# A change to a kernel

A Trainium2 kernel in raw Bass. Each change is traced through the code before it is run; then its result is given, and at the end why.

## The inputs

From the reference program:

~~~python
kernel_name = 'mk_prb_d1_jaxref_r8_6bd542'
~~~

The reference program's inputs, by name, type and shape:

~~~text
L0_attn_x: float32 [8, 512, 128]
L0_attn_delta: float32 [128, 2, 1]
L0_attn_alpha: float32 [128, 2, 1]
L0_attn_beta: float32 [128, 2, 1]
L0_attn_gamma: float32 [128, 2]
L0_attn_omega: float32 [128]
L0_ffn_Wg: float32 [4, 128, 4]
L0_ffn_bg: float32 [4, 4]
L0_ffn_W1: float32 [4, 128, 512]
L0_ffn_b1: float32 [4, 512]
L0_ffn_W2: float32 [4, 512, 128]
L0_ffn_b2: float32 [4, 128]
~~~

## The kernel

This version passes the check below. Parts that the changes do not touch are left out, as marked.

~~~python
from contextlib import ExitStack
from collections import namedtuple
import concourse.bass as bass
from concourse import mybir
F32 = mybir.dt.float32
F32R = mybir.dt.float32r
BF16 = mybir.dt.bfloat16
I32 = mybir.dt.int32
ALU = mybir.AluOpType
ACT = mybir.ActivationFunctionType
AX_X = mybir.AxisListType.X
P = 128
E = 4
R = 4
FC = 4
BLK = 512
HALF = 256
TILES = 4
GROUPS = 2
NB = 4
NT = NB * TILES
GT = NB * BLK
CLASSES = 6
EXTRAS = 5
# ... lines 25 to 41 left out
PHASES = [(0, 0), (1, 0), (0, 1), (1, 1), (0, 2), (1, 2), (0, 3), (1, 3)]
LAST = len(PHASES) - 1
FINAL_PHASES = (LAST - 1, LAST)
PAIRS = [(0, 1), (0, 2), (0, 3), (1, 3), (2, 3), (1, 2)]
SORTED_JOBS = "F0 F1 F2 F3 X0 X1 F4 X2 X3 X4 F5 F6 F7".split()
LAST_JOBS = "F0 F1 F2 F3 X0 X1 X2 X3 X4 F4 F5 F6 F7".split()
Job = namedtuple("Job", "p g kind i b e n turn")
def job_list():
    jobs, first = [], []
    for p, (g, r) in enumerate(PHASES):
        first.append(len(jobs))
        if p == 0:
            jobs += [Job(p, g, "D", i, i // E, i % E, BLK, i) for i in range(NB * E)]
        else:
            for turn, name in enumerate(LAST_JOBS if p == LAST else SORTED_JOBS):
                full, i = name[0] == "F", int(name[1])
                jobs.append(Job(p, g, name[0], i, i // 2 if full else None, None, BLK if full else HALF, turn))
    return jobs, first
JOBS, FIRST = job_list()
DENSE = FIRST[1]
NJ = len(JOBS)
STEPS = FC * NJ
def block_done(p, b):
    return 1 + max(j for j, job in enumerate(JOBS) if job.p == p and (job.kind == "X" or job.b == b))
# ... lines 66 to 116 stand in the diff
        if gate.key[:-1] == name[:-1] and gate.key[-1] <= name[-1] < gate.key[-1] + gate.nb:
            return n
# ... lines 119 to 140 stand in the diff
FIRST_NUMBER = 9
IN_TURN = (0, 1, 6, 7, 2, 3, 4, 5)
TABLE_STEPS = 7
def ema_and_routed_ffn_kernel(nc, x, delta, alpha, beta, gamma, omega, Wg, bg, W1, b1, W2, b2, out):
    B, T, H = x.shape
    F = W1.shape[2]
    N = delta.shape[1]
    EMA_SCALE = (1.0 / N) ** 0.5
    ROWS = E * FC + E + 1
    assert (B, T, H, F, N) == (GROUPS * NB, BLK, P, FC * P, 2)
# ... lines 151 to 153 left out
    with ExitStack() as ctx:
# ... lines 155 to 162 left out
        state = [sb(f"state{g}", [P, GT]) for g in range(GROUPS)]
        cur_hi = [sb(f"cur_hi{g}", [P, GT], F32R) for g in range(GROUPS)]
        cur_lo = [sb(f"cur_lo{g}", [P, GT], F32R) for g in range(GROUPS)]
        rows = [sb(f"rows{g}", [P, NT, RW]) for g in range(GROUPS)]
        sorted_rows = [nc.dram_tensor(f"sorted_rows{g}", [GT, RW], F32, kind="Internal").ap() for g in range(GROUPS)]
        job_c_dram = nc.dram_tensor("job_c_dram", [BHE, JCW], F32, kind="Internal").ap()
        gate_rows = [nc.dram_tensor(f"gate_rows{g}", [ZERO_GATE + HALF], F32, kind="Internal").ap()
                     for g in range(GROUPS)]
        w_all = sb("w_all", [P, E, 4 * F], F32R)
        w_job = sb("w_job", [P, WR, 4 * F], F32R)
        b_all = sb("b_all", [P, E, FC + 1])
        b_job = sb("b_job", [P, WR, FC + 1])
# ... lines 175 to 185 left out
        lg = sb("lg", [P, NT, E])
        top1 = sb("top1", [P, NT])
        beats = sb("beats", [P, NT, E, E])
        ties = sb("ties", [P, NT, E, E])
        rank = sb("rank", [P, NT, E])
        half_sel = sb("half_sel", [P, NT, E])
        below = sb("below", [P, NT, E])
        below_sel = sb("below_sel", [P, NT, E])
        gap = sb("gap", [P, NT])
        gate_arg = sb("gate_arg", [P, NT, E])
        gate_tanh = sb("gate_tanh", [P, NT, E])
        gate_T = sb("gate_T", [NT, BLK])
        member = sb("member", [P, CLASSES, NT], BF16)
        so_far = sb("so_far", [P, CLASSES, NT], BF16)
        restart = sb("restart", [P, CLASSES, NT])
# ... lines 201 to 206 left out
        place = sb("place", [P, CLASSES, NT])
        position = sb("position", [P, NT])
        position_i = [sb(f"position_i{g}", [P, NT], I32) for g in range(GROUPS)]
        ident_i = [sb(f"ident_i{g}", [P, NT], I32) for g in range(GROUPS)]
# ... lines 211 to 219 left out
        pick = sb("pick", [BHE, EXTRAS], BF16)
# ... lines 221 to 230 left out
        ema_in = sb("ema_in", [P, 4, N])
        ema_e = sb("ema_e", [P, 2, N])
        ema_s = sb("ema_s", [P, 2, N])
        ema_pa = sb("ema_pa", [P, N])
        ema_q = sb("ema_q", [P, N])
        ema_c = sb("ema_c", [P, 3, N])
        omega_half = sb("omega_half", [P, 1])
        zeros = weighted[0:1, TR - 1, 0:HALF]
        ema = sb("ema", [P, N, T])
# ... lines 240 to 246 left out
        misc = ps("misc", [P, BLK])
        logit_ps = [misc[:, g * NT * 2 * E:(g + 1) * NT * 2 * E].rearrange("p (t s e) -> p t s e", s=2, e=E)
                    for g in range(GROUPS)]
        rank_ps = misc[:, 256:256 + CLASSES * NT]
# ... lines 251 to 254 left out
        omega_col = cols[:, E * FC + E:ROWS]
# ... lines 256 to 270 left out
        x_stored = [sem(f"x_stored{g}") for g in range(GROUPS)]
# ... lines 272 to 275 left out
        consts = sem("consts")
# ... lines 277 to 282 left out
        side_psum = sem("side_psum")
        cols_ready = sem("cols_ready")
# ... lines 285 to 306 left out
        gate_step = sem("gate_step")
# ... lines 308 to 310 left out
        gate_ready = sem("gate_ready")
# ... lines 312 to 330 left out
        def tiles_of(b, nb=1):
            return slice(b * TILES, (b + nb) * TILES)
        def w1(job, c):
            w = w_all[:, job.e] if job.kind == "D" else w_job[:, slot(job)]
            return w[:, c * P:(c + 1) * P], w[:, F + c * P:F + (c + 1) * P]
        def w2(job, c):
            w = w_all[:, job.e] if job.kind == "D" else w_job[:, slot(job)]
            return w[:, 2 * F + c * P:2 * F + (c + 1) * P], w[:, 3 * F + c * P:3 * F + (c + 1) * P]
        def slot(job):
            return (FIRST[job.p] + job.turn - DENSE) % WR
        def uses(j):
            return (j - DENSE) // WR + 1
        def hi_count(s, on_dve):
            return sum(hi_on_dve(n) == on_dve for n in range(s + 1))
        def where(name):
# ... lines 346 to 353 stand in the diff
        @block.sync
        def _(sp):
            def load_w2(e):
                sp.dma_start(w2_raw[:, e].rearrange("p (c h) -> p c h", h=H),
                             W2[e].rearrange("(c p) h -> p c h", p=P)).then_inc(w2_in[e], 16)
            sp.dma_start(x_tok[:, 0:TILES, :], x_v[:, 0]).then_inc(x_in[0], 16)
            load_w2(0)
            sp.dma_start(x_tok[:, tiles_of(1), :], x_v[:, 1]).then_inc(x_in[1], 16)
            for e in range(1, E):
# ... lines 363 to 373 left out
            def job_weights(j):
                job = JOBS[j]
                n = (j - DENSE) % WR
                if j == FIRST[job.p]:
                    sp.wait_ge(table_ready, 3 * job.p)
                k = job.i if job.kind == "F" else 8 + job.i
# ... lines 380 to 383 left out
                if j >= DENSE + WR:
                    sp.wait_ge(z_full, FC * (j - WR + 1))
# ... lines 386 to 397 left out
            def gates_out(name):
                n = G_EVENTS.index(name)
                b0, nb = (name[2], 1) if name[1] == 0 else (0, NB)
                sp.wait_ge(spare_free, T_TURN[name] + 1)
                for b in range(b0, b0 + nb):
                    k = (b - b0) * TILES
                    sp.dma_start(gate_rows[PHASES[name[1]][0]][b * E * BLK:(b + 1) * E * BLK]
# ... lines 405 to 407 left out
            def broadcast_gate(j):
                job = JOBS[j]
                wait(sp, combined, j - GR + 1)
                if job.kind == "D":
                    start = (job.b * E + job.e) * BLK
                elif job.kind == "F":
# ... lines 414 to 416 left out
                src = gate_rows[job.g][start:start + BLK] if job.kind == "D" else gate_rows[job.g][bass.ds(start, job.n)]
                sp.dma_start(gate_bc[:, j % GR, 0:job.n], src.partition_broadcast(P)).then_inc(gate_bc_in[j % GR], 16)
            def store_x(b):
                sp.wait_ge(spare_free, T_TURN["A", b] + 1)
                sp.dma_start(out_v[b], x_tok[:, tiles_of(b), :]).then_inc(x_stored[b // NB], 16)
            sp.wait_ge(consts, 5)
            for g in range(GROUPS):
# ... lines 424 to 426 left out
            for j in range(NJ + 1):
                if DENSE <= j < NJ:
                    job_weights(j)
                if j > 0:
                    job = JOBS[j - 1]
                    if job.kind == "D" and job.e == 0:
                        gates_out(("G", 0, job.b))
                    if job.kind == "F" and job.i == 0:
                        gates_out(("G", job.p, 0))
                    broadcast_gate(j - 1)
                for b in range(B):
                    if j == T_AT["A", b] // FC + 3:
                        store_x(b)
        @block.gpsimd
        def _(pool):
# ... lines 442 to 467 left out
            def row_parts():
                pool.wait_ge(w_lo, 2 * E)
                for g in range(GROUPS):
                    pool.iota(ident_i[g][:], pattern=[[P, NT]], base=g * GT, channel_multiplier=1
# ... lines 472 to 476 left out
            def sort_consts():
# ... lines 478 to 489 left out
                pool.tensor_scalar(number_f[:], ident[0:BHE, 0:BHE], float(FIRST_NUMBER), 1.0, ALU.mult,
                                   ALU.add).then_inc(table_consts, 1)
                pool.wait_ge(table_consts, 8)
                pool.tensor_tensor(number_m[:], number_f[:], before_f[0:BHE, 0:BHE], ALU.add).then_inc(table_consts, 1)
# ... lines 494 to 498 left out
            def job_consts():
# ... lines 500 to 521 left out
                for c, pair in enumerate(PAIRS):
                    for i, e in enumerate(pair):
# ... lines 524 to 535 left out
            def ln_apply(b):
                pool.wait_ge(rstd_step, RSQRT_STEPS * (3 if b >= 4 else 4))
                for t in range(TILES):
                    n = b * TILES + t
                    ins = pool.tensor_scalar(rows[b // NB][:, n % NT, 0:H], x_tok[:, n, :], mv[:, n, 0:1],
                                             rstd[:, n:n + 1], ALU.subtract, ALU.mult)
                ins.then_inc(xn_ready, 1)
            def state_copy(b):
                pool.wait_ge(spare_free, T_TURN["N", b] + 1)
                pool.tensor_copy(state[0][:, block_cols(b)], xn_T[:, block_cols(b)]).then_inc(state_copied, 1)
            def split_lo(name):
                g, b = where(name)
                src = xn_T[:, name[1] * BLK:(name[1] + 1) * BLK] if name[0] == "N" else state[g][:, block_cols(b)]
                pool.wait_ge(cur_hi_ready, S_TURN[name] + 1)
# ... lines 550 to 552 left out
            def add(j):
                job = JOBS[j]
                if job.kind == "X":
# ... lines 556 to 563 left out
                if job.kind == "D":
                    pool.wait_ge(state_copied, job.b + 1)
                pool.tensor_tensor(state[job.g][:, cols_at], state[job.g][:, cols_at], weighted[:, j % TR, 0:job.n],
                                   ALU.add).then_inc(added, 1)
            def scatter(p, t):
                g = PHASES[p][0]
                if t == 0:
                    pool.wait_ge(position_ready, p)
                    pool.wait_ge(gate_ready, SORT_GATE[p] + 1)
# ... lines 573 to 579 left out
            def load_sorted(p):
                g = PHASES[p][0]
                pool.wait_ge(scattered, 16 * NT * p)
# ... lines 583 to 586 left out
            def gather(p, t):
                g = PHASES[p][0]
                if t == 0:
                    pool.wait_ge(ident_ready, p - FINAL_PHASES[0] + 1)
                    pool.wait_ge(x_stored[g], 16 * NB)
                pool.indirect_dma_start(x_tok[:, g * NT + t, :], None, out_rows[0:(g + 1) * GT],
                                        bass.IndirectOffsetOnAxis(ap=ident_i[g][:, t:t + 1], axis=0)).then_inc(x_gathered[t // TILES], 16)
            def finish(p, b):
                g = PHASES[p][0]
                pool.wait_ge(spare_free, T_TURN["P", p, b] + 1)
                for t in range(b * TILES, (b + 1) * TILES):
                    pool.indirect_dma_start(out_rows[0:(g + 1) * GT], bass.IndirectOffsetOnAxis(ap=ident_i[g][:, t:t + 1], axis=0),
                                            x_tok[:, g * NT + t, :], None).then_inc(out_done, 16)
# ... lines 600 to 603 left out
            for s in range(STEPS):
                j, c = divmod(s, FC)
                if c == 2 and j > 0:
                    add(j - 1)
# ... lines 608 to 617 left out
                for name, when in S_AT.items():
                    if when == s:
                        if name[0] == "N" and name[1] < NB:
                            state_copy(name[1])
                        split_lo(name)
                for p in SORT_GATE:
                    for t in range(NT):
                        if SCATTER_AT[p][t] == s:
                            scatter(p, t)
                    if LOAD_AT[p] == s:
                        load_sorted(p)
                for p in FINAL_PHASES:
                    for t in range(NT):
# ... lines 631 to 641 stand in the diff
        def _(act):
            act.dma_start(w1_raw[:, 0], W1[0]).then_inc(w1_in[0], 16)
            for n, v in enumerate((delta, alpha)):
                act.dma_start(ema_in[:, n, :], v.rearrange("d n o -> d (n o)")).then_inc(ema_coef_in, 16)
            act.dma_start(side[0:E * FC, :], b1.rearrange("e (c p) -> (e c) p", p=P)).then_inc(side_in, 16)
            act.dma_start(side[E * FC:E * FC + E, :], b2).then_inc(side_in, 16)
            act.dma_start(side[E * FC + E:ROWS, :], omega.rearrange("(o p) -> o p", o=1)).then_inc(side_in, 16)
            def split_weights_hi(e):
                act.wait_ge(w1_in[e], 16)
                nc.scalar.copy(w_all[:, e, 0:F], w1_raw[:, e]).then_inc(w_hi, 1)
                act.wait_ge(w2_in[e], 16)
                nc.scalar.copy(w_all[:, e, 2 * F:3 * F], w2_raw[:, e]).then_inc(w_hi, 1)
            def from_spare(name):
                act.wait_ge(spare_full, T_TURN[name] + 1)
                if name == ("N", 0):
                    act.wait_ge(cur_ready, 1)
                g, b = where(name)
                if name[0] == "N":
                    dst = xn_T[:, name[1] * BLK:(name[1] + 1) * BLK]
                    src = spare[:]
                elif name[0] == "I":
                    if name == ("I", 1, 0):
                        act.wait_ge(job_c_out, 16)
                    dst, src = state[g][:, block_cols(b)], spare[:]
                elif name[0] == "G":
                    n = G_EVENTS.index(name)
                    wait(act, gate_rows_out, 16 * gate_stores(n - 1))
                    nt = TILES if name[1] == 0 else NT
# ... lines 670 to 673 left out
                nc.scalar.copy(dst, src).then_inc(spare_free, 1)
# ... lines 675 to 680 left out
            nc.scalar.copy(cols[:], misc[:, 0:ROWS]).then_inc(cols_ready, 1)
            split_weights_hi(1)
            from_spare(("N", 0))
            act.wait_ge(cols_ready, 1)
            nc.scalar.copy(b_all[:, :, 0:FC], cols[:, 0:E * FC].rearrange("p (e c) -> p e c", c=FC)).then_inc(b_ready, 1)
            nc.scalar.copy(b_all[:, :, FC:FC + 1].rearrange("p e o -> p (e o)"),
                           cols[:, E * FC:E * FC + E]).then_inc(b_ready, 1)
            act.wait_ge(b_ready, 2)
            def gate_tanh_of(n):
                gate = GATES[n]
                act.wait_ge(gate_arg_done, n + 1)
                nc.scalar.activation(gate_tanh[:, tiles_of(gate.b0, gate.nb), :],
                                     gate_arg[:, tiles_of(gate.b0, gate.nb), :], ACT.Tanh).then_inc(tanh_done, 1)
# ... lines 694 to 696 left out
            for s in range(STEPS):
                    j, c = divmod(s, FC)
                    job = JOBS[j]
                    zs = z[:, s % ZR, 0:job.n]
                    if c == 0 and job.kind != "D":
                        act.wait_ge(job_b_in[slot(job)], 16 * uses(j))
                    bias = b_all[:, job.e, c:c + 1] if job.kind == "D" else b_job[:, slot(job), c:c + 1]
                    act.wait_ge(z_full, s + 1)
                    nc.scalar.activation(zs, zs, ACT.Gelu_apprx_tanh, bias=bias).then_inc(gelu_done, 1)
                    if not hi_on_dve(s):
                        act.wait_ge(gelu_done, s + 1)
# ... lines 708 to 718 stand in the diff
                            attention_tanh(batch)
        @block.vector
        def _(dve):
            def ln_stats(b):
                n0 = b * TILES
                for t in range(n0, n0 + TILES):
                    ins = dve.bn_stats(bn[:, t, :], x_tok[:, t, :])
                ins.then_inc(stats, 1)
                dve.wait_ge(stats, 2 * IN_TURN[b] + 1)
                for t in range(n0, n0 + TILES):
                    ins = dve.bn_aggr(mv[:, t, :], bn[:, t, :])
                ins.then_inc(stats, 1)
            def ln_rsqrt(k, b0, nb):
                here = tiles_of(b0, nb)
                n0 = RSQRT_STEPS * k
                dve.wait_ge(stats, 2 * (IN_TURN[b0] + nb))
                dve.tensor_scalar(var_eps[:, here], mv[:, here, 1], LN_EPS, None, ALU.add).then_inc(rstd_step, 1)
# ... lines 736 to 739 left out
                dve.tensor_scalar(rstd[:, here].bitcast(I32), half_bits[:, here], -1.0, float(RSQRT_MAGIC),
                                  ALU.mult, ALU.add).then_inc(rstd_step, 1)
                for i in range(NEWTON):
# ... lines 743 to 750 left out
                    dve.scalar_tensor_tensor(out=rstd[:, here], in0=newton[:, here], scalar=1.5, in1=rstd[:, here],
                                             op0=ALU.add, op1=ALU.mult).then_inc(rstd_step, 1)
# ... lines 753 to 777 left out
            def ema_coefficients():
                dve.wait_ge(ema_exp, 1)
                dve.wait_ge(ema_out_in, 32)
                dve.tensor_scalar(ema_s[:], ema_e[:], 1.0, None, ALU.add).then_inc(ema_chain, 1)
# ... lines 782 to 785 left out
                dve.wait_ge(ema_chain, 3)
                dve.tensor_scalar(ema_q[:], ema_pa[:], -1.0, 1.0, ALU.mult, ALU.add).then_inc(q_ready, 1)
                dve.tensor_tensor(ema_c[:, 0, :], ema_e[:, 0, :], ema_in[:, 2, :], ALU.mult).then_inc(ema_chain, 1)
                dve.tensor_scalar(ema_c[:, 1, :], ema_in[:, 3, :], EMA_SCALE, 0.5, ALU.mult,
                                  ALU.mult).then_inc(ema_chain, 1)
                dve.wait_ge(ema_chain, 5)
                dve.tensor_tensor(ema_c[:, 2, :], ema_c[:, 0, :], ema_c[:, 1, :], ALU.mult).then_inc(ema_chain, 1)
                dve.wait_ge(cols_ready, 1)
                dve.tensor_scalar(omega_half[:], omega_col, 0.5, None, ALU.mult).then_inc(ema_chain, 1)
            def misc_written(kind, key):
# ... lines 796 to 802 stand in the diff
                mine = lg[:, here, :].unsqueeze(3).broadcast_to([P, nt, E, E])
                other = lg[:, here, :].unsqueeze(2).broadcast_to([P, nt, E, E])
                if part == 0:
                    misc_written("gates", n)
                    bias = bg_bc[:, r:r + 1, :].broadcast_to([P, nt, E])
                    dve.tensor_tensor(lg[:, here, :], logit_ps[g][:, here, 0, :], bias, ALU.add).then_inc(gate_step, 1)
                    dve.wait_ge(gate_step, g0 + 1)
                    dve.tensor_tensor(lg[:, here, :], logit_ps[g][:, here, 1, :], lg[:, here, :],
                                      ALU.add).then_inc(logits_taken, 1)
                if part == 1:
# ... lines 813 to 819 left out
                if part == 2:
                    dve.wait_ge(gate_step, g0 + 5)
                    dve.tensor_tensor(beats[:, here], beats[:, here], ties[:, here], ALU.add).then_inc(gate_step, 1)
                    dve.wait_ge(gate_step, g0 + 6)
                    dve.tensor_reduce(rank[:, here, :], beats[:, here], AX_X, ALU.add).then_inc(gate_step, 1)
# ... lines 825 to 828 left out
                    dve.tensor_scalar(half_sel[:, here, :], rank[:, here, :], 2.0, 0.5, ALU.is_lt,
                                      ALU.mult).then_inc(gate_step, 1)
                if part == 3:
                    dve.wait_ge(gate_step, g0 + 9)
                    dve.tensor_tensor(below_sel[:, here, :], below[:, here, :], half_sel[:, here, :],
                                      ALU.mult).then_inc(gate_step, 1)
                    dve.wait_ge(gate_step, g0 + 10)
                    dve.tensor_reduce(gap[:, here], below_sel[:, here, :], AX_X, ALU.add).then_inc(gap_done, 1)
                    dve.wait_ge(gap_done, n + 1)
                    dve.tensor_tensor(gate_arg[:, here, :], below[:, here, :],
# ... lines 839 to 845 stand in the diff
                dve.wait_ge(tanh_done, n + 1)
                dve.scalar_tensor_tensor(out=rows[g][:, here, GATE_COL:GATE_COL + E], in0=gate_tanh[:, here, :],
                                         scalar=1.0, in1=half_sel[:, here, :], op0=ALU.add,
                                         op1=ALU.mult).then_inc(gate_ready, 1)
            def classes(n):
                here = tiles_of(GATES[n].b0, GATES[n].nb)
                nt = GATES[n].nb * TILES
                def chosen(e0, e1):
                    return half_sel[:, here, e0:e1].rearrange("p t e -> p e t")
# ... lines 855 to 860 left out
            def count_members(p):
# ... lines 862 to 864 left out
                dve.tensor_tensor_scan(so_far[:].rearrange("p c t -> p (c t)"), restart[:].rearrange("p c t -> p (c t)"),
                                       member[:].rearrange("p c t -> p (c t)"), 0.0, ALU.mult,
                                       ALU.add).then_inc(member_ready, 1)
            def positions(p, part):
                n0 = 4 * (p - 1)
                if part == 0:
                    misc_written("places", p)
                    dve.tensor_tensor_scan(ends[:], six[:], total_ps, 0.0, ALU.mult, ALU.add).then_inc(rank_step, 1)
# ... lines 873 to 875 left out
                    dve.tensor_tensor(place[:], rank_ps.rearrange("p (c t) -> p c t", c=CLASSES),
                                      starts[:].unsqueeze(2).broadcast_to([P, CLASSES, NT]),
                                      ALU.add).then_inc(rank_taken, 1)
                if part == 1:
                    dve.wait_ge(rank_taken, p)
                    dve.tensor_tensor(place[:], place[:], member[:], ALU.mult).then_inc(rank_step, 1)
                    dve.wait_ge(rank_step, n0 + 3)
                    dve.tensor_reduce(position[:], place[:].rearrange("p c t -> p t c"), AX_X,
                                      ALU.add).then_inc(rank_step, 1)
                    dve.wait_ge(rank_step, n0 + 4)
                    dve.tensor_copy(position_i[PHASES[p][0]][:], position[:]).then_inc(position_ready, 1)
            def job_part(name):
                return job_c[:, JC[name][0]:JC[name][1]].rearrange("p (k c) -> p k c", c=CLASSES)
            def table(p, part):
                n0 = TABLE_STEPS * (p - 1)
                if part == 0:
# ... lines 892 to 901 left out
                if part == 1:
# ... lines 903 to 907 left out
                if part == 2:
                    misc_written("pick", p)
                    dve.tensor_tensor(pick[:], job_c[:, JC["number"][0]:JC["number"][1]],
                                      order_ps.broadcast_to([BHE, EXTRAS]), ALU.is_equal).then_inc(picked, 1)
                if part == 3:
                    misc_written("table", p)
# ... lines 914 to 916 left out
                    dve.tensor_scalar(here[:, 18:23], jobs_ps[:, 18:23], float(HALF), float(ZERO_GATE), ALU.mult,
                                      ALU.add).then_inc(table_ready, 1)
                    dve.scalar_tensor_tensor(out=here[:, 23:31], in0=jobs_ps[:, 0:8], scalar=float(BLK), in1=gate_row[:],
                                             op0=ALU.mult, op1=ALU.add).then_inc(table_ready, 1)
            def idents(p):
                g = PHASES[p][0]
# ... lines 923 to 926 left out
            def split_hi(name):
                g, b = where(name)
                src = xn_T[:, name[1] * BLK:(name[1] + 1) * BLK] if name[0] == "N" else state[g][:, block_cols(b)]
# ... lines 930 to 934 left out
            def combine(j):
                job = JOBS[j]
                b2_col = b_all[:, job.e, FC:FC + 1] if job.kind == "D" else b_job[:, slot(job), FC:FC + 1]
                if j == 0:
                    dve.wait_ge(b_ready, 2)
                if job.kind != "D":
# ... lines 941 to 944 left out
                dve.scalar_tensor_tensor(out=weighted[:, j % TR, 0:job.n], in0=y[:, j % YR, 0:job.n], scalar=b2_col,
                                         in1=gate_bc[:, j % GR, 0:job.n], op0=ALU.add,
                                         op1=ALU.mult).then_inc(combined, 1)
            def attention(c, part):
                s0 = EMA_STEPS * c
                here = xn_T[:, c * BLK:(c + 1) * BLK]
                if part in (0, 1):
# ... lines 952 to 954 left out
                    dve.tensor_tensor_scan(ema[:, part, :], ema_q[:, part:part + 1].broadcast_to([P, T]), here, 0.0,
                                           ALU.mult, ALU.add).then_inc(ema_step, 1)
                if part == 2:
# ... lines 958 to 960 left out
                if part in (3, 4):
                    n = part - 3
                    dve.wait_ge(ema_step, s0 + 3 + n)
                    dve.scalar_tensor_tensor(out=pre[:], in0=ema[:, n, :], scalar=ema_c[:, 2, n:n + 1], in1=pre[:],
                                             op0=ALU.mult, op1=ALU.add).then_inc(ema_step, 1)
                if part == 5:
                    dve.wait_ge(pre_tanh_done, c + 1)
                    if c >= 1:
                        dve.wait_ge(spare_full, T_TURN["A", c - 1] + 1)
                    dve.scalar_tensor_tensor(out=attn[:], in0=pre_tanh[:], scalar=1.0, in1=pre[:],
                                             op0=ALU.add, op1=ALU.mult).then_inc(ema_step, 1)
            def add_attention(c):
                dve.wait_ge(spare_full, T_TURN["A", c] + 1)
                x_here = x_tok[:, tiles_of(c), :].rearrange("p t h -> p (t h)")
                dve.tensor_tensor(x_here, spare[:], x_here, ALU.add).then_inc(spare_free, 1)
            def add_rows(p, b):
                g = PHASES[p][0]
                dve.wait_ge(spare_full, T_TURN["P", p, b] + 1)
                dve.wait_ge(x_gathered[b], 16 * TILES * (p - FINAL_PHASES[0] + 1))
                here = x_tok[:, g * NT + b * TILES:g * NT + (b + 1) * TILES, :].rearrange("p t h -> p (t h)")
                dve.tensor_tensor(here, spare[:], here, ALU.add).then_inc(spare_free, 1)
            for part in range(4):
                gates(0, part)
            for s in range(STEPS):
                j, c = divmod(s, FC)
# ... lines 986 to 1008 left out
                if s == 4:
                    ema_coefficients()
                if s == 5:
                    dve.wait_ge(x_in[3], 16)
                    ln_stats(2)
                    ln_stats(3)
                if s == 6:
                    ln_rsqrt(3, 2, 2)
                for name, when in S_AT.items():
# ... lines 1018 to 1054 stand in the diff
            pe.wait_ge(consts, 2)
            def warm_up(count):
                for _ in range(count):
                    pe.transpose(z[:, ZR - 1, 0:P], ident[:], ident[:])
            def to_spare(name):
                turn = T_TURN[name]
                wait(pe, spare_free, turn)
                if name == ("N", 1):
                    pe.wait_ge(cur_ready, 1)
                if name[0] == "N":
                    if name[1] < 2:
                        pe.wait_ge(xn_first, name[1] + 1)
                    else:
                        pe.wait_ge(xn_ready, IN_TURN[name[1]] - 1)
                    g, b = where(name)
                    src = [rows[g][:, b * TILES + t, 0:H] for t in range(TILES)]
                elif name[0] == "P":
                    g, b = where(name)
                    pe.wait_ge(added, block_done(name[1], b))
                    src = [state[g][:, b * BLK + t * P:b * BLK + (t + 1) * P] for t in range(TILES)]
                elif name[0] == "I":
                    g, b = where(name)
                    pe.wait_ge(row_in[b], 16 * name[1])
                    src = [rows[g][:, b * TILES + t, 0:H] for t in range(TILES)]
# ... lines 1079 to 1085 stand in the diff
                            pe.wait_ge(row_in[k], 16 * name[1])
                        here = tiles_of(0, NB)
                    src = [rows[g][:, here, GATE_COL + e:GATE_COL + e + 1].rearrange("p t o -> p (t o)") for e in range(E)]
                else:
                    chunk = name[1]
                    pe.wait_ge(ema_step, EMA_STEPS * (chunk + 1))
                    src = [attn[:, t * P:(t + 1) * P] for t in range(TILES)]
                for t, part in enumerate(src):
                    ins = pe.transpose(spare[0:part.shape[1], t * P:(t + 1) * P], part, ident[:])
                ins.then_inc(spare_full, 1)
            def misc_read(kind, key):
                for other, done, times in (("gates", logits_taken, 1), ("places", rank_taken, 1), ("pick", picked, 1),
                                           ("table", table_ready, 3)):
                    wait(pe, done, times * misc_before(kind, key, other))
            def logits(name):
                g, b = where(name)
                n = gate_of(name)
                misc_read("logits", name)
# ... lines 1104 to 1106 left out
                pe.wait_ge(cur_ready, S_TURN[name] + 1)
                w = wg_split[:, GATES[n].r, :, :].rearrange("p s e -> p (s e)")
# ... lines 1109 to 1114 left out
            def ranks(p):
                pe.wait_ge(member_ready, p)
                misc_read("ranks", p)
                pe.matmul(rank_ps, before_m[:], member[:].rearrange("p c t -> p (c t)"), start=True, stop=False)
                pe.matmul(rank_ps, ones_m[:], so_far[:].rearrange("p c t -> p (c t)"), start=False, stop=True)
                pe.matmul(total_ps, ones_m[:], so_far[:, :, NT - 1:NT].rearrange("p c o -> p (c o)"), start=True,
                          stop=True).then_inc(rank_full, 1)
            def number_jobs(p):
                misc_read("order", p)
# ... lines 1124 to 1127 left out
            def collect_jobs(p):
                misc_read("jobs", p)
                pe.matmul(jobs_ps[:, 0:2 * NB], holds[:, 2:3], every_4th[:], start=True, stop=True)
                for k in range(3):
                    here = slice(2 * NB + k * EXTRAS, 2 * NB + (k + 1) * EXTRAS)
                    ins = pe.matmul(jobs_ps[:, here], units[:, k:k + 1], pick[:], start=True, stop=True)
# ... lines 1134 to 1141 left out
            def up(s):
                j, c = divmod(s, FC)
                job = JOBS[j]
                if c == 0:
                    if job.kind == "D" and job.e == 0:
                        pe.wait_ge(cur_ready, S_TURN["N", job.b] + 1)
                    if job.kind == "F":
                        pe.wait_ge(cur_ready, S_TURN["I", job.p, job.b] + 1)
                    if job.kind == "X":
                        pe.wait_ge(cur_ready, S_TURN["I", job.p, NB - 1] + 1)
                    if job.kind == "D" and job.b == 0:
                        pe.wait_ge(w_lo, 2 * job.e + 1)
                    if job.kind != "D":
                        pe.wait_ge(job_w1_in[slot(job)], 16 * uses(j))
                hi, lo = w1(job, c)
                here = bass.ds(extra_cols[job.i], HALF) if job.kind == "X" else block_cols(job.b)
# ... lines 1158 to 1161 left out
            def down(s):
                j, c = divmod(s, FC)
                job = JOBS[j]
                if c == 0:
                    if job.kind == "D" and job.b == 0:
                        pe.wait_ge(w_lo, 2 * job.e + 2)
                    if job.kind != "D":
# ... lines 1169 to 1175 left out
                ins = pe.matmul(dst, lo, h_hi[:, s % ZR, 0:job.n], start=False, stop=(c == FC - 1))
                if c == FC - 1:
# ... lines 1178 to 1181 left out
            to_spare(("N", 0))
            warm_up(8)
            logits(("N", 0))
            for s in range(LAG):
                up(s)
            for s in range(STEPS):
                if s + LAG < STEPS:
                    up(s + LAG)
                down(s)
                for p in SORT_GATE:
                    if ph(p, 0) == s:
                        load_extras(p)
                for name, when in T_AT.items():
                    if when == s:
                        to_spare(name)
                for name, when in L_AT.items():
                    if when == s:
                        logits(name)
                for p in SORT_GATE:
                    if RANK_AT[p] == s:
                        ranks(p)
                    if ORDER_AT[p] == s:
# ... lines 1204 to 1210 stand in the diff
def kernel(**inputs):
    import numpy as _np
    import concourse.bacc as _bacc
    from concourse import mybir as _mybir
    from concourse.bass_utils import run_bass_kernel_spmd as _run
    nc = _bacc.Bacc("TRN2", target_bir_lowering=False, num_devices=1)
    arrays, args = {}, []
    for name in _INS:
        a = _np.ascontiguousarray(inputs[name])
        arrays[f"in_{name}_dram"] = a
        args.append(nc.dram_tensor(f"in_{name}_dram", a.shape, _mybir.dt.from_np(a.dtype), kind="ExternalInput").ap())
    for i, (shape, dtype) in enumerate(_OUTS):
        dt = _mybir.dt.from_np(_np.dtype(dtype))
        args.append(nc.dram_tensor(f"out_{i}_dram", shape, dt, kind="ExternalOutput").ap())
    ema_and_routed_ffn_kernel(nc, *args)
    r = _run(nc, [arrays], core_ids=[0])
    got = tuple(r.results[0][f"out_{i}_dram"] for i in range(len(_OUTS)))
    return got[0]
~~~

## The check

Each version is built for the chip and then run in the instruction-level simulator with its race detector on. The run must end, and the outputs must be finite and agree with the reference within bounds. A version can fail by a data race, a semaphore race, a deadlock, NaN or inf, wrong values, a read of memory that it has not written, or a refusal by the build. The simulator fills memory that was never written with NaN and refuses most reads of bytes that still belong to an earlier tile.

## Change 1, to the kernel above

~~~diff
--- before.py
+++ after.py
@@ -66,51 +66,80 @@
 def hi_on_dve(s):
     return JOBS[s // FC].kind == "X" and s % FC == 3
 def ph(p, n):
-    return FC * FIRST[p] + n if p <= LAST else STEPS + n
-T_AT = {("N", 0): -4, ("N", 1): 1, ("N", 4): 5, ("N", 5): 7, ("N", 6): 10, ("N", 7): 13, ("N", 2): 16, ("N", 3): 26,
-        ("G", 0, 0): 3, ("G", 0, 1): 15, ("G", 0, 2): 33, ("G", 0, 3): 42,
-        ("P", 0, 0): 18, ("P", 0, 1): 34, ("P", 0, 2): 50, ("P", 0, 3): ph(1, 2)}
+    return FC * FIRST[p] + n
+SORTED = {
+    "P": (41, 43, 50, 54), "P copy": (45, 47, 54, 58), "P split": (43, 45, 52, 56), "P logits": (45, 47, 54, 58),
+    "I": (47, 52, 56, 59), "I copy": (51, 56, 60, 63), "I split": (51, 56, 60, 63), "G": 48, "G copy": 52,
+    "ema": (24, 25, 27, 30, 34, 37), "ema tanh": 37, "A": 37, "A add": 40,
+    "gates": (7, 8, 9, 10), "tanh": 13, "weights": 13, "count": 13, "ranks": 12, "places": (15, 15),
+    "pairs": (18, 20), "order": 20, "pick": 23, "jobs": 23, "table": 26,
+    "scatter": (16, 16, 17, 19, 21, 23, 24, 25, 27, 29, 31, 33, 35, 37, 39, 41), "load": 42}
+DENSE_PHASE = {
+    "N": (-4, 1, 16, 26, 5, 7, 10, 13), "N copy": (-4, 5, 20, 30, 9, 11, 14, 17), "N split": (-4, 5, 20, 30, 9, 11, 14, 17),
+    "N logits": (-4, 8, 23, 33, 12, 14, 17, 20),
+    "first gates": ((11, 12, 13, 14), (29, 30, 31, 32), (36, 37, 38, 39)), "first tanh": (15, 33, 40),
+    "first weights": (15, 33, 40), "G": (3, 15, 33, 42), "G copy": (7, 19, 37, 46),
+    "P": (18, 34, 50, 66), "P copy": (22, 38, 54, 70), "P split": (20, 36, 52, 68), "P logits": (23, 39, 55, 70),
+    "I": (55, 58, 60, 62), "I copy": (59, 62, 64, 66), "I split": (59, 62, 64, 66), "sorted G": 56, "sorted G copy": 60,
+    "gates": (23, 24, 25, 26), "tanh": 27, "weights": 27, "count": 27, "ranks": 27, "places": (30, 30),
+    "pairs": (38, 40), "order": 40, "pick": 43, "jobs": 43, "table": 46,
+    "scatter": (31, 32, 33, 35, 36, 37, 39, 40, 41, 43, 44, 45, 47, 48, 49, 51), "load": 52}
+LAST_PHASE = {
+    "P": (38, 40, 46, 52), "P add": (41, 43, 49, 55), "finish": (42, 44, 50, 56),
+    "ema": ((0, 1, 2, 3, 4, 7), (8, 9, 10, 11, 13, 17)), "ema tanh": (7, 17), "A": (8, 17), "A add": (11, 20),
+    "idents": 23, "gather": (24, 25, 26, 27, 28, 29, 30, 31, 32, 33, 34, 35, 36, 37, 38, 39)}
+BEFORE_LAST = {
+    "P add": (44, 46, 53, 57), "finish": (45, 47, 54, 58),
+    "idents": 0, "gather": (1, 1, 2, 2, 3, 3, 4, 4, 5, 5, 6, 6, 7, 7, 8, 8)}
+EMA_PHASE = (1, 2, 3, 4, 5, 6, LAST, LAST)
+def steps_of(p):
+    return DENSE_PHASE if p == 0 else SORTED
+def by_step(table):
+    return dict(sorted(table.items(), key=lambda entry: entry[1]))
+T_AT, COPY_AT, ADD_AT, S_AT, L_AT = {}, {}, {}, {}, {}
+for _b in range(GROUPS * NB):
+    T_AT["N", _b], COPY_AT["N", _b] = DENSE_PHASE["N"][_b], DENSE_PHASE["N copy"][_b]
+    S_AT["N", _b], L_AT["N", _b] = DENSE_PHASE["N split"][_b], DENSE_PHASE["N logits"][_b]
 for _b in range(NB):
-    T_AT["I", 1, _b] = (55, 57, 60, 62)[_b]
-T_AT["G", 1, 0] = 56
-for _p in range(1, LAST + 1):
+    T_AT["G", 0, _b], COPY_AT["G", 0, _b] = DENSE_PHASE["G"][_b], DENSE_PHASE["G copy"][_b]
+for _p in range(LAST):
     for _b in range(NB):
-        T_AT["P", _p, _b] = ph(_p, (41, 43, 50, 54)[_b])
-        if _p < LAST:
-            T_AT["I", _p + 1, _b] = ph(_p, (47, 52, 56, 59)[_b])
-    if _p < LAST:
-        T_AT["G", _p + 1, 0] = ph(_p, 48)
+        T_AT["P", _p, _b] = ph(_p, steps_of(_p)["P"][_b])
+        T_AT["I", _p + 1, _b] = ph(_p, steps_of(_p)["I"][_b])
+        COPY_AT["I", _p + 1, _b] = ph(_p, steps_of(_p)["I copy"][_b])
+        S_AT["I", _p + 1, _b] = ph(_p, steps_of(_p)["I split"][_b])
+        if _p in FINAL_PHASES:
+            ADD_AT["P", _p, _b] = ph(_p, BEFORE_LAST["P add"][_b])
+        else:
+            COPY_AT["P", _p, _b] = ph(_p, steps_of(_p)["P copy"][_b])
+            S_AT["P", _p, _b] = ph(_p, steps_of(_p)["P split"][_b])
+            L_AT["P", _p, _b] = ph(_p, steps_of(_p)["P logits"][_b])
+    T_AT["G", _p + 1, 0] = ph(_p, steps_of(_p)["sorted G" if _p == 0 else "G"])
+    COPY_AT["G", _p + 1, 0] = ph(_p, steps_of(_p)["sorted G copy" if _p == 0 else "G copy"])
+EMA_AT, EMA_TANH_AT = {}, {}
+for _b, _p in enumerate(EMA_PHASE):
+    _k = EMA_PHASE[:_b].count(LAST)
+    _ema, _tanh, _t, _add = (LAST_PHASE[key][_k] if _p == LAST else SORTED[key] for key in ("ema", "ema tanh", "A", "A add"))
+    EMA_AT[_b], EMA_TANH_AT[_b] = [ph(_p, n) for n in _ema], ph(_p, _tanh)
+    T_AT["A", _b], ADD_AT["A", _b] = ph(_p, _t), ph(_p, _add)
 for _b in range(NB):
-    T_AT["P", LAST, _b] = ph(LAST, (38, 40, 46, 52)[_b])
-EMA_PHASE = (1, 2, 3, 4, 5, 6, 7, 7)
-EMA_AT = {b: [ph(EMA_PHASE[b], n) for n in (24, 25, 27, 30, 34, 37)] for b in range(GROUPS * NB)}
-EMA_TANH_AT = {b: ph(EMA_PHASE[b], 37) for b in EMA_AT}
-for _b in EMA_AT:
-    T_AT["A", _b] = ph(EMA_PHASE[_b], 37)
-EMA_AT[6] = [ph(LAST, n) for n in (0, 1, 2, 3, 4, 7)]
-EMA_AT[7] = [ph(LAST, n) for n in (8, 9, 10, 11, 13, 17)]
-EMA_TANH_AT |= {6: ph(LAST, 7), 7: ph(LAST, 17)}
-T_AT |= {("A", 6): ph(LAST, 8), ("A", 7): ph(LAST, 17)}
-T_AT = dict(sorted(T_AT.items(), key=lambda kv: kv[1]))
+    T_AT["P", LAST, _b], ADD_AT["P", LAST, _b] = ph(LAST, LAST_PHASE["P"][_b]), ph(LAST, LAST_PHASE["P add"][_b])
+FINISH_AT = {(_p, _b): ph(_p, (LAST_PHASE if _p == LAST else BEFORE_LAST)["finish"][_b]) for _p in FINAL_PHASES for _b in range(NB)}
+IDENTS_AT = {_p: ph(_p, (LAST_PHASE if _p == LAST else BEFORE_LAST)["idents"]) for _p in FINAL_PHASES}
+GATHER_AT = {_p: [ph(_p, n) for n in (LAST_PHASE if _p == LAST else BEFORE_LAST)["gather"]] for _p in FINAL_PHASES}
+T_AT, S_AT, L_AT = by_step(T_AT), by_step(S_AT), by_step(L_AT)
 T_TURN = {name: n for n, name in enumerate(T_AT)}
+S_TURN = {name: n for n, name in enumerate(S_AT)}
 G_EVENTS = [name for name in T_AT if name[0] == "G"]
-ACT_LATER = 4
-DVE_LATER = 3
-S_AT = {}
-for _name, _at in T_AT.items():
-    if _name[0] in "NI" and _name != ("N", 0):
-        S_AT[_name] = _at + 4
-    elif _name[0] == "P" and _name[1] not in FINAL_PHASES:
-        S_AT[_name] = _at + 2
-S_AT = dict(sorted(S_AT.items(), key=lambda kv: kv[1]))
-S_TURN = {("N", 0): 0} | {name: n + 1 for n, name in enumerate(S_AT)}
-L_AT = {name: place + 2 for name, place in S_AT.items() if name[0] in "NP"}
-L_AT = dict(sorted(L_AT.items(), key=lambda kv: kv[1]))
-Gate = namedtuple("Gate", "key g r b0 nb start")
-GATES = [Gate(("N", 0), 0, 0, 0, 1, None), Gate(("N", 1), 0, 0, 1, 1, 11), Gate(("N", 4), 1, 0, 0, 4, 23),
-         Gate(("N", 2), 0, 0, 2, 1, 29), Gate(("N", 3), 0, 0, 3, 1, 36)]
+Gate = namedtuple("Gate", "key g r b0 nb parts tanh weights")
+FIRST_GATES = list(zip(DENSE_PHASE["first gates"], DENSE_PHASE["first tanh"], DENSE_PHASE["first weights"]))
+GATES = [Gate(("N", 0), 0, 0, 0, 1, (-3, -3, -3, -3), -3, -3), Gate(("N", 1), 0, 0, 1, 1, *FIRST_GATES[0]),
+         Gate(("N", 2), 0, 0, 2, 1, *FIRST_GATES[1]), Gate(("N", 3), 0, 0, 3, 1, *FIRST_GATES[2]),
+         Gate(("N", 4), 1, 0, 0, 4, DENSE_PHASE["gates"], DENSE_PHASE["tanh"], DENSE_PHASE["weights"])]
 for _p in range(LAST - 1):
-    GATES.append(Gate(("P", _p, 0), PHASES[_p][0], PHASES[_p][1] + 1, 0, 4, ph(_p + 1, 7)))
+    GATES.append(Gate(("P", _p, 0), PHASES[_p][0], PHASES[_p][1] + 1, 0, 4, tuple(ph(_p + 1, n) for n in SORTED["gates"]),
+                      ph(_p + 1, SORTED["tanh"]), ph(_p + 1, SORTED["weights"])))
+GATES.sort(key=lambda gate: gate.parts[0])
 G_TURN = {gate.key: n for n, gate in enumerate(GATES)}
 def gate_of(name):
     for n, gate in enumerate(GATES):
@@ -119,22 +148,21 @@
     raise KeyError(name)
 SORT_GATE = {p: G_TURN["N", 4] if p == 1 else G_TURN["P", p - 2, 0] for p in range(1, LAST + 1)}
 GROUP_GATES = list(SORT_GATE.values())
-RANK_AT = {p: GATES[SORT_GATE[p]].start + 4 for p in SORT_GATE}
-ORDER_AT = {p: ph(p - 1, 40 if p == 1 else 20) for p in SORT_GATE}
-JOBS_AT = {p: ORDER_AT[p] + 3 for p in SORT_GATE}
-MISC = [(-4, 1, "logits", ("N", 0)), (-3, 0, "gates", 0)]
-MISC += [(place, 1, "logits", name) for name, place in L_AT.items()]
-MISC += [(gate.start, 0, "gates", n) for n, gate in enumerate(GATES) if n > 0]
+def sort_steps(key):
+    found = {p: steps_of(p - 1)[key] for p in SORT_GATE}
+    return {p: ph(p - 1, n) if isinstance(n, int) else [ph(p - 1, k) for k in n] for p, n in found.items()}
+COUNT_AT, RANK_AT, PLACE_AT = sort_steps("count"), sort_steps("ranks"), sort_steps("places")
+PAIRS_AT, ORDER_AT, PICK_AT = sort_steps("pairs"), sort_steps("order"), sort_steps("pick")
+JOBS_AT, TABLE_AT = sort_steps("jobs"), sort_steps("table")
+SCATTER_AT, LOAD_AT = sort_steps("scatter"), sort_steps("load")
+MISC = [(place, "logits", name) for name, place in L_AT.items()]
+MISC += [(gate.parts[0] - 1.5, "gates", n) for n, gate in enumerate(GATES)]
 for _p in SORT_GATE:
-    MISC += [(RANK_AT[_p], 1, "ranks", _p), (RANK_AT[_p] + 3, 0, "places", _p), (ORDER_AT[_p], 1, "order", _p),
-             (ORDER_AT[_p] + 3, 0, "pick", _p), (JOBS_AT[_p], 1, "jobs", _p), (JOBS_AT[_p] + 3, 0, "table", _p)]
-MISC = [(kind, key) for _, _, kind, key in sorted(MISC, key=lambda entry: entry[:2])]
+    MISC += [(RANK_AT[_p], "ranks", _p), (PLACE_AT[_p][0] - 1.5, "places", _p), (ORDER_AT[_p], "order", _p),
+             (PICK_AT[_p] - 1.5, "pick", _p), (JOBS_AT[_p], "jobs", _p), (TABLE_AT[_p] - 1.5, "table", _p)]
+MISC = [(kind, key) for _, kind, key in sorted(MISC, key=lambda entry: entry[0])]
 def misc_before(kind, key, other):
     return sum(k == other for k, _ in MISC[:MISC.index((kind, key))])
-SCATTER_AT = {p: [ph(p - 1, n) for n in (14, 15, 17, 19, 21, 23, 24, 25, 27, 29, 31, 33, 35, 37, 39, 41)] for p in SORT_GATE}
-SCATTER_AT[1] = [31 + n + n // 3 for n in range(NT)]
-LOAD_AT = {p: SCATTER_AT[p][-1] + 1 for p in SORT_GATE}
-GATHER_AT = {LAST - 1: [ph(LAST - 1, 1 + n // 2) for n in range(NT)], LAST: [ph(LAST, 24 + n) for n in range(NT)]}
 JC = {"hi": (0, 18), "lo": (18, 36), "coef": (36, 54), "unit": (54, 57), "number": (57, 62)}
 JCW = 62
 BHE = NB * 2 * E
@@ -346,8 +374,6 @@
             if name[0] == "N":
                 return name[1] // NB, name[1] % NB
             return PHASES[name[1]][0], name[2]
-        def by_act(name):
-            return name[0] != "A" and not (name[0] == "P" and name[1] in FINAL_PHASES)
         def gate_stores(n):
             return n + 1 + sum(NB - 1 for name in G_EVENTS[:n + 1] if name[1] > 0)
         block = ctx.enter_context(nc.Block())
@@ -631,11 +657,11 @@
                         if GATHER_AT[p][t] == s:
                             gather(p, t)
                     for b in range(NB):
-                        if T_AT["P", p, b] + DVE_LATER + 1 == s:
+                        if FINISH_AT[p, b] == s:
                             finish(p, b)
             add(NJ - 1)
             for b in range(NB):
-                if T_AT["P", LAST, b] + DVE_LATER + 1 >= STEPS:
+                if FINISH_AT[LAST, b] >= STEPS:
                     finish(LAST, b)
             pool.wait_ge(out_done, 16 * B * TILES)
         @block.scalar
@@ -708,11 +734,11 @@
                         nc.scalar.copy(h_hi[:, s % ZR, 0:job.n], zs).then_inc(hi_act, 1)
                     if s == 0:
                         gate_tanh_of(0)
-                    for name, when in T_AT.items():
-                        if by_act(name) and name != ("N", 0) and when + ACT_LATER == s:
+                    for name in T_AT:
+                        if name in COPY_AT and COPY_AT[name] == s:
                             from_spare(name)
                     for n, gate in enumerate(GATES):
-                        if n > 0 and gate.start + 4 == s:
+                        if gate.tanh == s:
                             gate_tanh_of(n)
                     for batch, when in EMA_TANH_AT.items():
                         if when == s:
@@ -796,7 +822,7 @@
                 for other, done in (("logits", logits_full), ("ranks", rank_full), ("order", order_full), ("jobs", jobs_full)):
                     wait(dve, done, misc_before(kind, key, other))
             def gates(n, part):
-                key, g, r, b0, nb, _ = GATES[n]
+                key, g, r, b0, nb = GATES[n][:5]
                 here = tiles_of(b0, nb)
                 nt = nb * TILES
                 g0 = GATE_STEPS * n
@@ -839,7 +865,7 @@
                                       gap[:, here].unsqueeze(2).broadcast_to([P, nt, E]),
                                       ALU.subtract).then_inc(gate_arg_done, 1)
             def gate_weights(n):
-                key, g, r, b0, nb, _ = GATES[n]
+                key, g, r, b0, nb = GATES[n][:5]
                 here = tiles_of(b0, nb)
                 if n in (0, SORT_GATE[1]):
                     dve.wait_ge(row_consts, 3 * g + 3)
@@ -1018,37 +1044,35 @@
                     if when == s:
                         split_hi(name)
                 for n, gate in enumerate(GATES):
-                    for part in range(4):
-                        if n > 0 and gate.start + part == s:
+                    for part, when in enumerate(gate.parts):
+                        if when == s:
                             gates(n, part)
-                    if n > 0 and gate.start + 4 == s:
+                    if gate.weights == s:
                         gate_weights(n)
                         if n in GROUP_GATES:
                             classes(n)
                 for p in SORT_GATE:
-                    if RANK_AT[p] == s:
+                    if COUNT_AT[p] == s:
                         count_members(p)
-                    for part in range(2):
-                        if RANK_AT[p] + 3 == s:
+                    for part, when in enumerate(PLACE_AT[p]):
+                        if when == s:
                             positions(p, part)
-                    for part, when in enumerate((ORDER_AT[p] - 2, ORDER_AT[p], ORDER_AT[p] + 3, JOBS_AT[p] + 3)):
+                    for part, when in enumerate((*PAIRS_AT[p], PICK_AT[p], TABLE_AT[p])):
                         if when == s:
                             table(p, part)
                 for p in FINAL_PHASES:
-                    if GATHER_AT[p][0] - 1 == s:
+                    if IDENTS_AT[p] == s:
                         idents(p)
-                    for b in range(NB):
-                        if T_AT["P", p, b] + DVE_LATER == s:
-                            add_rows(p, b)
                 for batch, steps in EMA_AT.items():
                     for part, when in enumerate(steps):
                         if when == s:
                             attention(batch, part)
-                    if T_AT["A", batch] + DVE_LATER == s:
-                        add_attention(batch)
+                for name, when in ADD_AT.items():
+                    if when == s:
+                        add_attention(name[1]) if name[0] == "A" else add_rows(name[1], name[2])
             combine(NJ - 1)
             for b in range(NB):
-                if T_AT["P", LAST, b] + DVE_LATER >= STEPS:
+                if ADD_AT["P", LAST, b] >= STEPS:
                     add_rows(LAST, b)
         @block.tensor
         def _(pe):
@@ -1079,7 +1103,7 @@
                 elif name[0] == "G":
                     g, b = where(name)
                     if name[1] == 0:
-                        pe.wait_ge(gate_ready, (1, 2, 4, 5)[b])
+                        pe.wait_ge(gate_ready, G_TURN["N", b] + 1)
                         here = tiles_of(b)
                     else:
                         for k in range(NB):
@@ -1204,7 +1228,9 @@
                         number_jobs(p)
                     if JOBS_AT[p] == s:
                         collect_jobs(p)
-            to_spare(("P", LAST, NB - 1))
+            for name, when in T_AT.items():
+                if when >= STEPS:
+                    to_spare(name)
 _INS = ['L0_attn_x', 'L0_attn_delta', 'L0_attn_alpha', 'L0_attn_beta', 'L0_attn_gamma', 'L0_attn_omega',
         'L0_ffn_Wg', 'L0_ffn_bg', 'L0_ffn_W1', 'L0_ffn_b1', 'L0_ffn_W2', 'L0_ffn_b2']
 _OUTS = [((8, 512, 128), 'float32')]
~~~

### Trace

1. Hunks in order.
- Schedule tables replace `ACT_LATER`/`DVE_LATER` arithmetic. They set `T_AT`, `COPY_AT`, `ADD_AT`, `S_AT`, `L_AT`, the EMA tables, `FINISH_AT`, `IDENTS_AT` and `GATHER_AT`.
- `S_AT` and `L_AT` now hold `("N", 0)`; `Gate` gains `parts`, `tanh`, `weights`, and `GATES` is sorted.
- The `sort_steps` tables arrive, and `MISC` gets one numeric sort key. It governs waits on `logits_full`, `rank_full`, `order_full`, `jobs_full`, `logits_taken`, `rank_taken`, `picked`, `table_ready`, all for the PSUM tile `misc`.
- `by_act` goes; `finish` on gpsimd follows `FINISH_AT`.
- ACT: `from_spare` follows `COPY_AT`, `gate_tanh_of` follows `gate.tanh`.
- DVE: `GATES[n][:5]`; gates, weights, count, places, table, idents and adds follow tables.
- PE: the `gate_ready` count comes from `G_TURN`; the tail `to_spare` becomes a loop.

2. `ph(p, n)` loses its branch for `p > LAST`. The calls use p from 0 to LAST, with `_p + 1` at most LAST. The removed branch is never needed.

3. T events. Dense: N at -4, 1, 16, 26, 5, 7, 10, 13, then G at 3, 15, 33, 42 and P at 18, 34, 50, and `("P",0,3)` at 66. The old value was `ph(1, 2)`; the dense phase has 16 jobs, so 64 + 2 = 66. Sorted phases give 41, 43, 50, 54 and 47, 52, 56, 59 with G at 48, as before. LAST gives 38, 40, 46, 52. Thirteen jobs make 52 steps, so only `("P", LAST, 3)` has `when >= STEPS`, and the new PE tail loop issues just that one.

4. Copies and adds. The copies are T + 4 (`"P copy"` 45, 47, 54, 58 from 41, 43, 50, 54; G 52 from 48). The adds are T + 3 (44, 46, 53, 57; A 40 from 37; last phase 11 and 20 from 8 and 17). `finish` is one step later, which equals the old offsets. P events of the final phases are absent from `COPY_AT`, which replaces `by_act`. A is absent too. These match.

5. Could `("N", 0)` in `S_AT` shift turns? It sorts first at -4, so its turn is 0 and the rest are n + 1, as the old expression gave. No loop over `range(STEPS)` reaches -4, so nothing is issued twice. PE still calls `logits(("N", 0))` by hand.

6. Gate order. First parts are -3, 11, 23, 29, 36, then 7 into each sorted phase. That sorts as N0, N1, N4, N2, N3, so `G_TURN["N", b] + 1` for b = 0..3 is 1, 2, 4, 5. The old tuple was (1, 2, 4, 5).

7. Does PE block at `ranks(p)` in step 12 while DVE counts in step 13? `pe.wait_ge(member_ready, p)` needs DVE step 13, which follows `gate_weights`, which needs ACT `tanh` at step 13. ACT step 13 waits `z_full` 14, from `up(13)`. PE issues `up(s + LAG)` before step 12's `ranks`, so any LAG of at least 1 covers it. The latest job ending by then is job 2, whose `down(11)` is already issued. The printed lines form no cycle. The exact LAG line is left out.

8. `MISC` in a middle stretch. Entries: logits N7 20, gates N4 23 - 1.5 = 21.5, logits N2 and P00 23, ranks 27, gates N2 27.5, places 28.5, logits N3 33, gates N3 34.5. Gate N4 needs logits N4..N7 (12, 14, 17, 20), all counted before 21.5. Gate N2 at 27.5 follows its logits at 23. In sorted phases: gates 5.5, ranks 12, places 13.5, order 20, pick 21.5, jobs 23, table 24.5. Each reader follows its writer.

9. `MISC` at the start. `MISC = [(place, "logits", name) ...]` gives logits N0 the key -4, from `"N logits"` beginning with -4. `(gate.parts[0] - 1.5, "gates", n)` gives gate 0 the key -3 - 1.5 = -4.5. Since -4.5 is below -4, the sorted list starts `("gates", 0)`, `("logits", ("N", 0))`. The old list was explicit: -4 for logits, -3 for gates. Does anything else restore the order?

10. DVE side. `gates(0, 0)` calls `misc_written("gates", 0)`, whose wait on `logits_full` is `misc_before("gates", 0, "logits")`. The index is 0, so the count is 0; the other three are 0 as well. A count of 0 holds nothing. The following lines are printed without a gap: bias, then `dve.tensor_tensor(lg[:, here, :], logit_ps[g][:, here, 0, :], bias, ALU.add)`, then `dve.wait_ge(gate_step, g0 + 1)`, then the read of half 1 that increments `logits_taken`. No wait there asks for the logits matmul.

11. PE side. `misc_read("logits", ("N", 0))` now waits for `logits_taken` at 1 × 1 = 1, because gates 0 precedes it. Before the change that count was 0. So PE cannot write N0's logits until DVE has performed both reads of them. This is not a cycle, since DVE has no logits wait to block it: DVE reads, increments, and PE then writes. Nor is it an unordered pair: the first read is closed by `gate_step` before the second, and the second's increment precedes the matmuls. A data race between these accesses is therefore not the form.

12. What do the reads find? `logit_ps[0]` covers `misc` columns 0 to 127; tiles 0..3 cover columns 0 to 31, eight per tile. The only earlier visible content of `misc` is the constants, read by ACT as `misc[:, 0:ROWS]` with ROWS = 16 + 4 + 1 = 21. Half 0 of tile 3 is columns 24..27 and half 1 is 28..31, beyond column 20. The first logits for those columns are exactly the matmuls now held behind the reads. No printed line writes them earlier. Per the Trainium skill's PSUM page, only TensorE, VectorE and ScalarE can write PSUM, so no DMA or gpsimd fill could do it; an initial clear in left-out lines is not shown.

13. Consequence order. The first `tensor_tensor` of `gates(0, 0)` reads columns 24..27 unwritten, in the prologue, before any dense job's gates. NaN would then follow into `lg`, and columns 0..20 would give constants in place of logits. The source read comes first.

14. Remaining places. Tables pairs (18, 20), pick 23, table 26 equal the old ORDER/JOBS offsets. Scatter starts at 16, behind `position_ready` from DVE step 15. `idents` at 0 and 23 precede gathers at 1 and 24. Nothing failing earlier appears.

15. Forecast. The fault of steps 9 to 12 is fixed by program constants and holds on every schedule: gate 0 reads its PSUM logits before they can be written. It should appear first as a read of unwritten PSUM. NaN is the nearest alternative label for the same event, and wrong values would arise only if left-out lines had filled the bank.

Verdict before the run: it reads memory that it has not written, or goes out of bounds (chance of passing: 4 in 100).

### Result

The version failed with a data race.

~~~text
PsumBankConflict: PSUM bank conflict (core 0): DVE READ(misc) and the earlier Activation READ(misc) both use PSUM bank 7, partitions 0-31, and nothing orders them: the earlier instruction is Activation instruction #11 and engine DVE is only synchronized with Activation instructions through #0.
Prior Instruction I-4732 : ACT TensorCopy wait:S[side_psum]>=1 out=[dt.float32@cols_set:[[21, 128], [1, 21]]] in=[dt.float32@misc_set:[[512, 128], [1, 21]]]  update:S[cols_ready]++1
Current Instruction I-6755 : DVE TensorTensor wait:S[consts]>=4 out=[dt.float32@lg_set:[[64, 128], [1, 16]]] in=[dt.float32@misc_set:[[512, 128], [8, 4], [1, 4]], dt.float32@bg_bc_set:[[16, 128], [0, 4], [1, 4]]] op=AluOpType.add  update:S[gate_step]++1
~~~

## Trying a fix

Steps 9 and 10 found it: without its `logits_full` wait, DVE I-6755 is unordered against ACT I-4732 in bank 7. The `- 1.5` also misorders the `"P"` gates: 69.5 and 5.5 precede their last logits at 70 and 6, against step 8. Offset 0.5 mends all.

~~~diff
--- before.py
+++ after.py
@@ -157,5 +157,5 @@
 SCATTER_AT, LOAD_AT = sort_steps("scatter"), sort_steps("load")
 MISC = [(place, "logits", name) for name, place in L_AT.items()]
-MISC += [(gate.parts[0] - 1.5, "gates", n) for n, gate in enumerate(GATES)]
+MISC += [(gate.parts[0] - 0.5, "gates", n) for n, gate in enumerate(GATES)]
 for _p in SORT_GATE:
     MISC += [(RANK_AT[_p], "ranks", _p), (PLACE_AT[_p][0] - 1.5, "places", _p), (ORDER_AT[_p], "order", _p),
~~~

Gate 0 sorts at -3.5, after its logits at -4; `"P"` gates sort at 70.5 and 6.5, after the logits at 70 and 6. Places, pick and table keys have no PE entry within their last step, so they stay. No storage or increment changes. The remaining risk is a moved step hidden so far: PE logits at 23 wait for the gate part in DVE step 23, and ranks at 12 for count at 13, which likely hold with the left-out lag. Chance of passing: 88 in 100.

The patched version passed the check.

The run confirms that the patched version, not run on a chip, passes. The patch cures the fault: gate 0 gets key -3.5 and its `logits_full` wait back. It gives up no printed overlap and no part of the change. The shift of the `"P"` gates to 70.5 and 6.5 follows from the printed tables, but no run tested it alone. The forecast's "likely hold with the left-out lag" was a guess at left-out lines.

## Why change 1 failed

The Trainium skill's PSUM page counts ScalarE-read with VectorE-read on one bank and quadrant as a collision. Before the change, `MISC` put the first logits at -4 and gate 0 at -3, and the resulting wait on PE also ordered DVE after the Activation copy. How PE comes after that copy is not printed.

A chip could be harmed (not run): overlapping reads give error 1004 and mostly wrong data.

The trace in hindsight. Steps 9 and 10 found the inversion and the lost wait correctly. Step 11 then concluded that "A data race between these accesses is therefore not the form" after pairing DVE only with PE. Step 12 quoted the third party, ACT reading `misc[:, 0:ROWS]`, but used it only to list columns. The trace never asked whether those two reads need an order. `gates(0, 0)` has no printed wait on `cols_ready`; the DVE wait for it stands in `ema_coefficients`, called at step 4, after the prologue gates. That pair was visible, and it made a data race the form to rank first, over a read of unwritten memory. Steps 13 and 15 carry the same miss: step 15's forecast of an unwritten read as the first fault is false, and its alternatives leave the race out. The conflict was reported at the same DVE read, so the run does not test whether that read would also have met unwritten columns.

Step 8 listed the sorted gates at 5.5 but not the `"P"` logits that run over from the phase before: 58 - 52 = 6. Its "Each reader follows its writer" is therefore false there, and for the dense phase's last `"P"` logits as well.

Steps 3, 4 and 14 compare old and new offsets but omit real shifts. N logits move one step later (N1 from 7 to 8), as do the first three dense P logits (22, 38, 54 to 23, 39, 55). The dense phase's `("I", 1, 1)` moves from 57 to 58, and its copy and split from 61 to 62. In sorted phases ranks go from 11 to 12, the count, tanh and gate weights from 11 to 13, the places from 14 to 15, and the first two scatters from 14 and 15 to 16. The patched version keeps all of these.

To carry over. When a sort key that decides semaphore counts is rewritten, compute the key of the first entries, including hand-placed ones such as -3 and -4, and of entries that run over a phase's end. Where a wait drops out, check the PSUM access against every engine on that bank and quadrant, reads by ScalarE and VectorE included.
